# A change to a kernel

A Trainium2 kernel in raw Bass. Each change is traced through the code before it is run; then its result is given, and at the end why.

## The inputs

From the reference program:

~~~python
kernel_name = 'mk_early_fusion_d1_tok_img1024_r4_623484'
~~~

The reference program's inputs, by name, type and shape:

~~~text
x: float32 [64, 3, 96, 96]
txt: float32 [64, 32, 256]
L0_tok_W_lin: float32 [256, 768]
L0_tok_b_lin: float32 [256]
L0_tok_class_token: float32 [1, 1, 256]
L0_tok_position_embeddings: float32 [1, 37, 256]
L0_attn_w_qkv: float32 [256, 768]
L0_attn_w_out: float32 [256, 256]
L0_attn_b_out: float32 [256]
L0_ffn_norm1_w: float32 [256]
L0_ffn_Wq: float32 [256, 256]
L0_ffn_Wk: float32 [256, 64]
L0_ffn_Wv: float32 [256, 64]
L0_ffn_Wo: float32 [256, 256]
L0_ffn_norm2_w: float32 [256]
L0_ffn_router_w: float32 [256, 8]
L0_ffn_router_b: float32 [8]
L0_ffn_W1: float32 [8, 256, 1024]
L0_ffn_b1: float32 [8, 1024]
L0_ffn_W2: float32 [8, 256, 1024]
L0_ffn_b2: float32 [8, 1024]
L0_ffn_W3: float32 [8, 1024, 256]
L0_ffn_b3: float32 [8, 256]
~~~

## The kernel

This version passes the check below. Parts that the changes do not touch are left out, as marked.

~~~python
import numpy as np
import concourse.bass as bass
from concourse import mybir
from contextlib import ExitStack, contextmanager
F32 = mybir.dt.float32
BF16 = mybir.dt.bfloat16
U32 = mybir.dt.uint32
F32R = mybir.dt.float32r
ALU = mybir.AluOpType
ACT = mybir.ActivationFunctionType
AX = mybir.AxisListType
B = 64
D = 256
KC = D // 128
# ... lines 15 to 19 left out
SP_ = SEQ + 1
ROWS = B * SP_
NT = ROWS // 128
ET = (NPATCH + 2) // 2
NPAIR = (SEQ - 1) // 2
WT = NPAIR // 2
H = 16
HD = 16
G = 4
KV6 = 6
E = 8
FF = 1024
FC = FF // 128
WP = FC
W3P = 4
EARLY = 3
# ... lines 36 to 42 stand in the diff
ZR = 7
XC = D + 2
PAD = 128 * ZR
@contextmanager
def pairs(eng, lo, hi):
    with eng.Fori(0, (hi - lo) // 2) as p:
        yield 2 * p + lo
def each_tile(eng, lo, hi, body):
    body(lo, lo % 2)
    body(lo + 1, (lo + 1) % 2)
    end = lo + 2 + (hi - lo - 2) // 2 * 2
    with pairs(eng, lo + 2, end) as i:
        body(i, lo % 2)
        body(i + 1, (lo + 1) % 2)
    if end < hi:
        body(hi - 1, (hi - 1) % 2)
class Chain:
    def __init__(self, eng, sem, per_tile):
        self.eng, self.sem, self.per_tile, self.n = eng, sem, per_tile, per_tile
    def tile(self, i):
        assert self.n == self.per_tile
        self.base, self.n = i * self.per_tile, 0
    def __call__(self, ins):
        ins.then_inc(self.sem, 1)
        self.n += 1
        assert self.n <= self.per_tile
        self.eng.wait_ge(self.sem, self.base + self.n)
# ... lines 70 to 85 left out
def program(nc, xp, emb, txt, w_lin, w_qkv, w_out, b_out, cnt, ident_h, mask_h, rope_h,
            n1w, wq, wk, wv, wo, n2w, rw, rb, w1, b1, w2, b2, w3, b3, route_h, expert_h, out):
    ctx = ExitStack()
    def dram(name, shape):
        return nc.dram_tensor(name, shape, F32).ap()
# ... lines 91 to 93 left out
    xs_d = dram("xs_d", [MT * R, XC])
# ... lines 95 to 100 left out
    with ctx:
        def sb(name, shape, dt=F32):
            return ctx.enter_context(nc.sbuf_tensor(name, shape, dt))
        def carve(region, *shape):
            n = int(np.prod(shape[1:]))
            ap = region[0][0:shape[0], region[1]:region[1] + n]
            region[1] += n
            assert region[1] <= region[0].shape[-1]
            if len(shape) == 2:
                return ap
            names = "abcd"[:len(shape) - 1]
            return ap.rearrange(f"p ({' '.join(names)}) -> p {' '.join(names)}", **dict(zip(names, shape[1:])))
        def sem(name):
            return ctx.enter_context(nc.semaphore(name))
        bank = [ctx.enter_context(nc.psum_tensor(f"bank{i}", [128, 512], F32)) for i in range(8)]
        @contextmanager
        def over():
            with ExitStack() as own:
                yield lambda name, shape, dt=F32: own.enter_context(nc.sbuf_tensor(name, shape, dt))
        with over() as own:
            w12 = [own(f"w12_{s}", [128, 2 * KC, FF])[:] for s in range(2)]
            w3s = [own(f"w3s{s}", [128, FC, D])[:] for s in range(2)]
        with over() as own:
            w12l = [own(f"w12l{s}", [128, 2 * KC, FF], F32R)[:] for s in range(2)]
            w3l = [own(f"w3l{s}", [128, FC, D], F32R)[:] for s in range(2)]
            w12h = [own(f"w12h{s}", [128, 2 * KC, FF], F32R)[:] for s in range(2)]
            w3h = [own(f"w3h{s}", [128, FC, D], F32R)[:] for s in range(2)]
# ... lines 128 to 133 stand in the diff
        wqkv_sb = sb("wqkv_sb", [128, KC, 3 * D])
        wout_sb = sb("wout_sb", [128, KC, D])
        bout_sb = sb("bout_sb", [1, D])
        cnt_sb = sb("cnt_sb", [1, 3, 128])
        rope_sb = sb("rope_sb", [128, 2, SP_])
        n1w_sb = sb("n1w_sb", [128, 2])
        rope_e = sb("rope_e", [128, 2, SP_])
        rope_o = sb("rope_o", [128, 2, SP_])
        wq_sb = sb("wq_sb", [128, KC, 4, 128])
        wk_sb = sb("wk_sb", [128, KC, 128])
        wv_sb = sb("wv_sb", [128, KC, G * HD])
        wo_sb = sb("wo_sb", [128, KC, D])
        n2w_sb = sb("n2w_sb", [128, D])
        rw_sb = sb("rw_sb", [128, KC, E])
        rb_sb = sb("rb_sb", [128, E])
        mask_f = sb("mask_f", [SP_, SP_])
        mask_b = sb("mask_b", [SP_, G, SP_], BF16)
        ident_b = sb("ident_b", [128, 128], BF16)
# ... lines 152 to 160 stand in the diff
        s_const = sem("s_const")
        s_setup = sem("s_setup")
        s_zero = sem("s_zero")
        s_zeroed = sem("s_zeroed")
        s_fill = sem("s_fill")
        ab = [mem, 0]
        h_sb = carve(ab, 128, NT, D)
        u_sb = carve(ab, 128, NT, D)
        region_b = [mem, ab[1]]
        xin = [carve(ab, 128, PC, 128) for s in range(2)]
        erow = [sb(f"erow{s}", [4, 128 + D]) for s in range(2)]
# ... lines 172 to 176 left out
        qkv = [carve(ab, 128, 3 * D) for s in range(2)]
# ... lines 178 to 183 left out
        kvw = [carve(ab, 128, KV6, 2 * D) for s in range(2)]
        qw = [carve(ab, 128, 2, D) for s in range(2)]
        prod = carve(ab, 128, 2 * KV6 * D)
# ... lines 187 to 192 left out
        ow = [carve(ab, 128, 2, D) for s in range(2)]
# ... lines 194 to 196 left out
        ac = [carve(region_b, 128, 2, D) for s in range(2)]
        resc = [carve(region_b, 128, D) for s in range(2)]
        oT = [carve(ab, 128, D) for s in range(2)]
        usl = [carve(ab, 128, 2, D) for s in range(2)]
        lst = [sb(f"lst{s}", [128, 6]) for s in range(2)]
        lmv = [sb(f"lmv{s}", [128, 2]) for s in range(2)]
        lr = [sb(f"lr{s}", [128, 6]) for s in range(2)]
        l_tr, l_oT, l_mm, l_h1, l_mv, l_rs, l_u = (
            sem(n) for n in ("l_tr", "l_oT", "l_mm", "l_h1", "l_mv", "l_rs", "l_u"))
        l_st = [sem(f"l_st{s}") for s in range(2)]
        l_ch, l_cp = sem("l_ch"), sem("l_cp")
        xg = [carve(region_b, SP_, 2, D) for s in range(2)]
# ... lines 209 to 216 stand in the diff
        pT = [carve(region_b, SP_, G, SP_) for s in range(2)]
        rec = carve(region_b, SP_, 4, G)
        og = [carve(region_b, SP_, 2, D) for s in range(2)]
        b_in = [sem(f"b_in{s}") for s in range(2)]
# ... lines 221 to 227 stand in the diff
        ssq = [carve(region_b, 128, 1) for s in range(2)]
        r3 = [carve(region_b, 128, 2) for s in range(2)]
        x2 = [carve(region_b, 128, D) for s in range(2)]
        x2T = [carve(region_b, 128, D) for s in range(2)]
        lg_all = sb("lg_all", [128, NT, E])
        topv_all = sb("topv_all", [128, NT, 2])
        topi_all = sb("topi_all", [128, NT, 2])
        c_in = [sem(f"c_in{s}") for s in range(2)]
        c_tr, c_aT, c_mm, c_h2, c_sq, c_rs, c_x2, c_res, c_xtr, c_x2T, c_rt, c_lg = (
            sem(n) for n in ("c_tr", "c_aT", "c_mm", "c_h2", "c_sq", "c_rs", "c_x2", "c_res", "c_xtr", "c_x2T", "c_rt",
# ... lines 238 to 243 stand in the diff
        tinc = sb("tinc", [128, NT, E])
        slotv = sb("slotv", [128, NT, E])
        cmp = sb("cmp", [128, E, 36])
        ntile = sb("ntile", [128, E])
        tend = sb("tend", [128, E])
        base_e = sb("base_e", [128, E])
        ecmp = sb("ecmp", [1, MT, E])
        eidx = sb("eidx", [1, MT])
        eidx_u = sb("eidx_u", [1, MT], U32)
        slot_f = sb("slot_f", [128, 2, NT])
        wts = sb("wts", [128, 2, NT])
# ... lines 255 to 257 left out
        xsc = [carve(region_b, 128, 2, 2 * XC) for s in range(2)]
# ... lines 259 to 262 left out
        b1s = [carve(region_m, 128, FC) for s in range(2)]
        b2s = [carve(region_m, 128, FC) for s in range(2)]
        b3s = [carve(region_m, 128, D) for s in range(2)]
        xm = [carve(region_m, 128, 2, XC) for s in range(2)]
        sil = [carve(region_m, 128, R) for s in range(2)]
        hT = [carve(region_m, 128, R) for s in range(2)]
        ym = [carve(region_m, 128, 2, D) for s in range(2)]
# ... lines 270 to 283 left out
        def need(eng, s, v):
            if not (isinstance(v, int) and v <= 0):
                eng.wait_ge(s, v)
# ... lines 287 to 293 left out
        CONSTS = [(wout_sb[:], w_out), (bout_sb[:], b_out), (cnt_sb[:], cnt), (rope_sb[:], rope_h),
                  (n1w_sb[:], n1w), (wq_sb[:], wq), (wk_sb[:], wk), (wv_sb[:], wv), (wo_sb[:], wo),
                  (n2w_sb[:], n2w.partition_broadcast(128)), (rw_sb[:], rw),
                  (rb_sb[:], rb.partition_broadcast(128)), (mask_f[:], mask_h), (route_f[:], route_h),
                  (expc[:], expert_h)]
        @block.sync
        def _(sp):
# ... lines 301 to 328 left out
            for dst, src in FIRST[:2]:
                sp.dma_start(dst, src).then_inc(s_first, 16)
# ... lines 331 to 338 left out
            for dst, src in CONSTS:
                sp.dma_start(dst, src).then_inc(s_const, 16)
# ... lines 341 to 352 left out
            def step(j, s, normed, patches):
# ... lines 354 to 368 left out
                if not isinstance(j, int) or 2 <= j < 2 + MT * R // 128 // ZR:
                    sp.dma_start(xs_d[bass.ds((j - 2) * ZR * 128, ZR * 128), :].rearrange("(p r) n -> p r n", p=128),
# ... lines 371 to 388 left out
            with pairs(sp, 2, NGRP) as g:
                b_step(g, 0)
                b_step(g + 1, 1)
            store_b(NGRP - 2, 0)
            store_b(NGRP - 1, 1)
            stored(sp, b_st, 0, NGRP)
# ... lines 395 to 420 left out
            def load_w12(j, s):
                ex = expert(j)
                for n, w in enumerate((w1, w2)):
                    sp.dma_start(w12[s][:, n * KC:(n + 1) * KC, :],
# ... lines 425 to 459 left out
        def _(pe):
            psE = [bank[0][:, 0:D], bank[1][:, 0:D]]
            psT = [bank[2][:, 0:D], bank[3][:, 0:D]]
            psQ = [(bank[4], bank[5]), (bank[6], bank[7])]
            pe.wait_ge(s_first, 16 * len(FIRST))
            def transposes(dst, src):
                for c in range(KC):
                    last = pe.transpose(dst[:, c * 128:(c + 1) * 128], src[:, c * 128:(c + 1) * 128], ident[:])
# ... lines 468 to 480 left out
            def project(i, s):
                pe.wait_ge(a_xnT, i + 1)
                need(pe, a_qkv, i - 1)
                for n, (lo, hi) in enumerate(((0, 512), (512, 768))):
                    for c in range(KC):
                        last = pe.matmul(psQ[s][n][:, 0:hi - lo], xnT[s][:, c * 128:(c + 1) * 128],
                                         wqkv_sb[:, c, lo:hi], start=(c == 0), stop=(c == KC - 1))
# ... lines 488 to 508 left out
            def l_part(j, s):
# ... lines 510 to 515 left out
                for q in range(2):
                    pe.wait_ge(l_oT, 2 * j + q + 1)
                    need(pe, l_h1, 2 * j + q - 1)
                    for c in range(KC):
# ... lines 520 to 530 left out
                    turn(2 * j + 6 + n, n)
                for n in range(normed):
                    project(2 * j + 6 + n, n)
                for n in range(patches):
                    embed(2 * j + 8 + n, n)
            steps(pe, step)
            l_part(WT - 1, 0)
            pe.wait_ge(l_h1, NT - 1)
            pe.wait_ge(a_qkv, NT)
            pe.wait_ge(s_setup, 1)
            psA, psB, psO, psP = bank[:4]
            psX = psA
# ... lines 543 to 549 stand in the diff
                        last = pe.transpose(psX[:, o:o + SP_], xg[s][:, m, par:D:2], ident[0:SP_, 0:SP_])
                last.then_inc(b_xt, 1)
            def qkv_b(g, s):
                pe.wait_ge(b_rope, g + 1)
                for i in range(4):
                    ps = (psA, psB)[i // 2]
                    for c in range(KC):
                        pe.matmul(ps[:, (i % 2) * 2 * SP_:(i % 2 + 1) * 2 * SP_], wq_sb[:, c, i, :], xr[:, c, :],
                                  start=(c == 0), stop=(c == KC - 1))
                for c in range(KC):
                    pe.matmul(psA[:, 4 * SP_:6 * SP_], wk_sb[:, c, :], xr[:, c, :],
                              start=(c == 0), stop=(c == KC - 1))
                for m in range(2):
                    for c in range(KC):
                        last = pe.matmul(psB[0:SP_, 4 * SP_ + m * 64:4 * SP_ + (m + 1) * 64],
                                         xr[:, c, m * SP_:(m + 1) * SP_], wv_sb[:, c, :],
                                         start=(c == 0), stop=(c == KC - 1))
                last.then_inc(b_qkv, 1)
            def scores(g, s, u):
# ... lines 569 to 580 stand in the diff
                pe.wait_ge(b_e, n + 1)
                need(pe, b_pt, n)
                for gr in range(G):
                    last = pe.transpose(psP[0:SP_, gr * SP_:(gr + 1) * SP_], p_sb[u % 4][:, gr, :],
                                        ident[0:SP_, 0:SP_])
                last.then_inc(b_t, 1)
            def values(g, s, u):
                n = 8 * g + u
                pe.wait_ge(b_pt, n + 1)
                if u % 4 == 0:
                    need(pe, b_on, 2 * g + u // 4)
                for gr in range(G):
                    o = (u % 4 * G + gr) * (HD + 1)
                    last = pe.matmul(psO[0:SP_, o:o + HD + 1], pT[u % 2][:, gr, :], v1[s][:, u // 4, gr, :],
# ... lines 595 to 601 left out
            def group(g, s, first=False, last=False):
                for u in range(U):
# ... lines 604 to 612 left out
                    if u == X_TURN and not last:
                        x_turn(g + 1, 1 - s)
                    if u == PROJECT and not last:
# ... lines 616 to 618 left out
            with pairs(pe, 2, NGRP - 2) as g:
                group(g, 0)
                group(g + 1, 1)
            group(NGRP - 2, 0)
            group(NGRP - 1, 1, last=True)
            values(NGRP - 1, 1, U - 1)
            pe.wait_ge(b_on, 2 * NGRP)
            psXT = [bank[4][:, 0:D], bank[5][:, 0:D]]
            psL = [bank[6][:, 0:E], bank[7][:, 0:E]]
# ... lines 628 to 632 left out
            def c_project(i, s):
                pe.wait_ge(c_aT, i + 1)
                need(pe, c_h2, i - 1)
                for c in range(KC):
                    last = pe.matmul(psE[s], aT[s][:, c * 128:(c + 1) * 128], wo_sb[:, c, :],
                                     start=(c == 0), stop=(c == KC - 1))
# ... lines 639 to 643 left out
            def c_route(i, s):
                pe.wait_ge(c_x2T, i + 1)
                need(pe, c_lg, i - 1)
                for c in range(KC):
                    last = pe.matmul(psL[s], x2T[s][:, c * 128:(c + 1) * 128], rw_sb[:, c, :],
                                     start=(c == 0), stop=(c == KC - 1))
# ... lines 650 to 682 left out
            pe.matmul(bank[0][:, 0:NT * E], tri_b[:], om, start=True, stop=True)
            pe.matmul(bank[1][:, 0:NT * E], ones_b[:], om, start=True, stop=True).then_inc(d_cnt, 1)
            pe.wait_ge(d_slot, 1)
            psM = [bank[0], bank[1]]
            psH = [bank[2 + k] for k in range(4)]
            psY = [bank[6], bank[7]]
            def m_turn(j, s):
                pe.wait_ge(m_x[s], ((j - s) // 2 + 1) * 16 if isinstance(j, int) else (j - s) * 8 + 16)
                need(pe, m_xT, j - 1)
                for c in range(KC):
# ... lines 693 to 696 left out
            def three(ps, wh, wl, xh, xl):
                parts = [(c, w, x) for c in range(len(wh)) for w, x in ((wh, xh), (wh, xl), (wl, xh))]
                for q, (c, w, x) in enumerate(parts):
                    last = pe.matmul(ps, w[c], x[c],
                                     start=(q == 0), stop=(q == len(parts) - 1))
                return last
            def m_up(j, s):
                pe.wait_ge(m_xT, j + 1)
                for k in range(FC):
                    pe.wait_ge(m_wlo, WP * j + k + 1)
                    need(pe, m_hT, FC * j + k - 3)
                    for n in range(2):
                        wh, wl = ([w[s][:, n * KC + c, k * 128:(k + 1) * 128] for c in range(KC)]
                                  for w in (w12h, w12l))
                        xh, xl = ([x[:, c * R:(c + 1) * R] for c in range(KC)] for x in (xmh, xml))
                        last = three(psH[k % 4][:, n * R:(n + 1) * R], wh, wl, xh, xl)
                    last.then_inc(m_h, 1)
            def m_down(j, s):
                need(pe, m_yo, j - 1)
                pe.wait_ge(m_w3lo, W3P * (j + 1))
                for m in range(2):
                    parts = [(k, h, w) for k in range(FC) for h, w in ((hTh, w3h[s]), (hTh, w3l[s]), (hTl, w3h[s]))]
                    for q, (k, h, w) in enumerate(parts):
# ... lines 720 to 729 left out
            each_tile(pe, 0, MT - 1, m_step)
# ... lines 731 to 733 left out
        def _(act):
            psT = [bank[2][:, 0:D], bank[3][:, 0:D]]
            psE = [bank[0][:, 0:D], bank[1][:, 0:D]]
            def h0_out(i, s):
                act.wait_ge(a_emb, i + 1)
                apart(act)
                rows = slice(0, B if isinstance(i, int) and i == ET - 1 else 128)
                act.copy(h_sb[rows, bass.ds(i, 1), :].rearrange("p o n -> p (o n)"), psE[s][rows, :])\
# ... lines 742 to 748 left out
            def l_norm(i, s, dst):
# ... lines 750 to 754 left out
                act.activation(dst, h, ACT.Identity, bias=lr[s][:, 5:6], scale=lr[s][:, 3:4]).then_inc(l_u, 1)
# ... lines 756 to 759 left out
            def a_turned(i, s):
                act.wait_ge(a_tr, i + 1)
                need(act, a_mm, i - 1)
                act.copy(xnT[s][:], psT[s]).then_inc(a_xnT, 1)
            def qkv_out(i, s):
                act.wait_ge(a_mm, i + 1)
                need(act, a_st[s], (i - s) * 16)
                act.copy(qkv[s][:, 0:512], bank[4 + 2 * s][:, :])
                act.copy(qkv[s][:, 512:768], bank[5 + 2 * s][:, 0:D]).then_inc(a_qkv, 1)
# ... lines 769 to 796 left out
            def l_turned(i, q):
                act.wait_ge(l_tr, i + 1)
                need(act, l_mm, i - 1)
                act.copy(oT[q][:], psT[q]).then_inc(l_oT, 1)
# ... lines 801 to 815 left out
                    qkv_out(2 * j + 6 + n, n)
                for n in range(patches):
                    h0_out(2 * j + 8 + n, n)
            steps(act, step)
            l_turned(2 * WT - 2, 0)
            l_turned(2 * WT - 1, 1)
            l_norms(WT - 1, 0)
            act.wait_ge(l_st[1], 32 * (WT // 2))
            l_norm(NT - 1, 0, usl[1][:, 0])
            psA, psB = bank[0], bank[1]
            psP = bank[3]
# ... lines 827 to 837 stand in the diff
            def b_exp(g, u):
                n = 8 * g + u
                act.wait_ge(b_p, n + 1)
                p = p_sb[u % 4][:].rearrange("p g k -> p (g k)")
                act.activation(p, p, ACT.Exp, scale=float(HD) ** -0.5).then_inc(b_e, 1)
            def b_pT(g, u):
                n = 8 * g + u
                act.wait_ge(b_t, n + 1)
                need(act, b_pv, n - 1)
                act.copy(pT[u % 2][:].rearrange("p g k -> p (g k)"), psP[0:SP_, 0:CW]).then_inc(b_pt, 1)
            def b_group(g, s, first=False, last=False):
                for u in range(U):
# ... lines 850 to 857 left out
                    if u == KEEP and not last:
# ... lines 859 to 864 left out
            with pairs(act, 2, NGRP - 2) as g:
                b_group(g, 0)
                b_group(g + 1, 1)
            b_group(NGRP - 2, 0)
            b_group(NGRP - 1, 1, last=True)
            b_pT(NGRP - 1, U - 1)
            psXT = [bank[4][:, 0:D], bank[5][:, 0:D]]
            def c_aTe(i, s):
                act.wait_ge(c_tr, i + 1)
                need(act, c_mm, i - 1)
                act.copy(aT[s][:], psT[s]).then_inc(c_aT, 1)
# ... lines 876 to 880 left out
            def c_x2Te(i, s):
                act.wait_ge(c_x2, i + 1)
                apart(act)
                act.copy(u_sb[:, bass.ds(i, 1), :].rearrange("p o n -> p (o n)"), x2[s][:])
                act.wait_ge(c_xtr, i + 1)
                need(act, c_rt, i - 1)
                act.copy(x2T[s][:], psXT[s]).then_inc(c_x2T, 1)
# ... lines 888 to 905 left out
            def s_tile(i, s, q):
                rows = xsc[s][:, q].rearrange("p (k n) -> p k n", k=2)
                act.copy(rows[:, :, 0:D], u_sb[:, bass.ds(i, 1), :].to_broadcast([128, 2, D]))
                act.copy(rows[:, :, D:XC], meta[:, bass.ds(i, 1), :, :].rearrange("p o k n -> p (o k) n"))
                for k in range(2):
                    last = act.copy(idx[s][q][k][:], slot_f[:, k, bass.ds(i, 1)])
# ... lines 912 to 917 left out
            each_tile(act, 0, WT, s_pair)
            act.wait_ge(s_out[1], 64 * (WT // 2))
            s_tile(NT - 1, 1, 0)
            psM = [bank[0], bank[1]]
            def m_silu(j, s, k):
# ... lines 923 to 926 left out
                act.activation(sil[k % 2][:], bank[2 + k % 4][:, 0:R], ACT.Silu, bias=b1s[s][:, k:k + 1])\
                   .then_inc(m_sil, 1)
            def m_hhigh(j, k):
# ... lines 930 to 932 left out
                act.copy(hTh[:, k, :], hT[k % 2]).then_inc(m_hh, 1)
            def m_in(j, s):
                act.wait_ge(m_tr, j + 1)
                act.copy(xmh, psM[s][:, :]).then_inc(m_xh, 1)
            def w12_high(j, s, p):
                if p == 0:
                    act.wait_ge(m_w12[s], (j - s) * 16 + 32)
                cols = slice(p * FF // WP, (p + 1) * FF // WP)
                act.copy(w12h[s][:, :, cols], w12[s][:, :, cols]).then_inc(m_whi, 1)
            def w3_high(j, s, p):
                if p == 0:
                    act.wait_ge(m_w3[s], (j - s) * 8 + 16)
                rows = slice(p * FC // W3P, (p + 1) * FC // W3P)
                act.copy(w3h[s][:, rows, :], w3s[s][:, rows, :]).then_inc(m_w3hi, 1)
# ... lines 947 to 971 left out
            each_tile(act, 0, MT - 1, m_tile)
# ... lines 973 to 975 left out
        def _(pool):
# ... lines 977 to 980 left out
            ca = Chain(pool, a_cp, 2)
            def a_scale(i, s):
# ... lines 983 to 986 left out
                ca(nc.gpsimd.tensor_scalar(r1[s][:, 0:1], mv[s][:, 1:2], 1e-5, None, ALU.add))
                ca(nc.gpsimd.tensor_tensor(r1[s][:, 1:2], r1[s][:, 0:1], half[:, 0:1], ALU.pow))
                apart(pool)
                nc.gpsimd.tensor_scalar(r1[s][:, 2:3], r1[s][:, 1:2], mv[s][:, 0:1], -1.0, ALU.mult, ALU.mult)\
# ... lines 991 to 993 left out
            cl = Chain(pool, l_cp, 2)
            def l_scale(i, s):
# ... lines 996 to 999 left out
                nc.gpsimd.tensor_scalar(lr[s][:, 0:1], lmv[s][:, 1:2], 1e-5, None, ALU.add)
                cl(nc.gpsimd.tensor_scalar(lr[s][:, 1:2], lmv[s][:, 1:2], 1.0 + 1e-6, 1e-11, ALU.mult, ALU.add))
                cl(nc.gpsimd.tensor_tensor(lr[s][:, 2:4], lr[s][:, 0:2], half[:], ALU.pow))
                apart(pool)
                nc.gpsimd.tensor_scalar(lr[s][:, 4:6], lr[s][:, 2:4], lmv[s][:, 0:1], -1.0, ALU.mult, ALU.mult)\
                  .then_inc(l_rs, 1)
            cw = Chain(pool, w_cp, 2)
            def w_weights(j):
# ... lines 1008 to 1012 left out
                cw(g.tensor_tensor(smax[:], erec[:], expc[:, edge:edge + 2].unsqueeze(2).to_broadcast([128, 2, 32]),
                                   ALU.mult))
                cw(g.tensor_tensor(ew[:], ew[:], smax[:].unsqueeze(3).to_broadcast([128, 2, 32, 4]), ALU.mult))
                apart(pool)
                g.tensor_copy(w6[:, :, 0:2], ew[:, 0, :, 0:2])
                g.tensor_copy(w6[:, :, 4:6], ew[:, 1, :, 2:4])
                g.tensor_tensor(w6[:, :, 2:4], ew[:, 0, :, 2:4], ew[:, 1, :, 0:2], ALU.add).then_inc(w_wt, 1)
            def step(j, s, normed, patches):
                if isinstance(j, int) and j == 0:
                    pool.wait_ge(s_const, 16 * len(CONSTS))
                    nc.gpsimd.tensor_copy(zero[:, :, XC - 1], expc[:, pad_rows:pad_rows + ZR]).then_inc(s_fill, 1)
                for n in range(normed):
                    a_scale(2 * j + 6 + n, n)
                w_weights(j)
                if not (isinstance(j, int) and j < 1):
                    l_scale(2 * j - 2, 0)
                    l_scale(2 * j - 1, 1)
# ... lines 1030 to 1035 stand in the diff
                pool.wait_ge(c_sq, i + 1)
                need(pool, c_x2, i - 1)
                apart(pool)
                cc(nc.gpsimd.tensor_scalar(r3[s][:, 0:1], ssq[s][:], 1.0 / D, 1e-6, ALU.mult, ALU.add))
                nc.gpsimd.tensor_tensor(r3[s][:, 1:2], r3[s][:, 0:1], half[:, 0:1], ALU.pow).then_inc(c_rs, 1)
                need(pool, c_st[s], (i - s) * 8)
                apart(pool)
                nc.gpsimd.tensor_tensor(resc[s][:].unsqueeze(1), h2c[s][:].unsqueeze(1), h_sb[:, bass.ds(i, 1), :],
                                        ALU.add).then_inc(c_res, 1)
            each_tile(pool, 0, NT, c_tile)
            pool.wait_ge(d_slot, 1)
            pool.wait_ge(s_zeroed, 16 * (MT * R // 128 // ZR + 2))
            def s_tile(i, s, q):
                pool.wait_ge(s_row, i + 1)
                apart(pool)
                for k in range(2):
                    nc.gpsimd.indirect_dma_start(
                        out=xs_d[:, :], out_offset=bass.IndirectOffsetOnAxis(ap=idx[s][q][k][:], axis=0),
                        in_=xsc[s][:, q, k * XC:(k + 1) * XC], in_offset=None).then_inc(s_out[s], 16)
# ... lines 1055 to 1057 left out
            each_tile(pool, 0, WT, s_pair)
            s_tile(NT - 1, 1, 0)
            stored(pool, c_st, 0, NT)
            def m_rows(j, s):
# ... lines 1062 to 1065 left out
                for m in range(2):
                    nc.gpsimd.tensor_copy(idm[s][m][:], xm[s][:, m, XC - 1:XC])
                nc.gpsimd.tensor_copy(wm[s][:], xm[s][:, :, D]).then_inc(m_meta, 1)
            def m_add(j, s):
# ... lines 1070 to 1073 left out
                for m in range(2):
                    nc.gpsimd.indirect_dma_start(
                        out=out_f[:, :], out_offset=bass.IndirectOffsetOnAxis(ap=idm[s][m][:], axis=0),
                        in_=ym[s][:, m], in_offset=None, compute_op=ALU.add).then_inc(o_st[s], 16)
# ... lines 1078 to 1081 left out
            each_tile(pool, 0, MT - 1, m_step)
            m_add(MT - 1, 1)
        @block.vector
        def _(dve):
            v = nc.vector
            psE = [bank[0][:, 0:D], bank[1][:, 0:D]]
            ca = Chain(dve, a_ch, 1)
# ... lines 1089 to 1101 left out
            cl = Chain(dve, l_ch, 1)
# ... lines 1103 to 1108 left out
            def l_add(i, s):
# ... lines 1110 to 1112 left out
                v.tensor_tensor(h, psE[s].unsqueeze(1), h, ALU.add).then_inc(l_h1, 1)
# ... lines 1114 to 1116 left out
            cw = Chain(dve, w_ch, 6)
            def w_tile(j, s, l_adds, stats):
# ... lines 1119 to 1122 left out
                cw(v.tensor_tensor(pv, qw[s].unsqueeze(2).to_broadcast([128, 2, KV6, D]),
                                   kk.unsqueeze(1).to_broadcast([128, 2, KV6, D]), ALU.mult))
                cw(v.tensor_reduce(sc[:].rearrange("p q h k -> p q k h"),
                                   prod.rearrange("p (q k h d) -> p q k h d", q=2, k=KV6, h=H), AX.X, ALU.add))
                win = bass.AP(sc[:].tensor, sc[:].offset, [list(sc[:].ap[0]), [2, 2], [KV6, 32], [1, 4]])
                cw(v.tensor_reduce(smax[:], win, AX.X, ALU.max))
                v.tensor_tensor(ew[:], win, smax[:].unsqueeze(3).to_broadcast([128, 2, 32, 4]), ALU.subtract)\
# ... lines 1130 to 1132 left out
                cw(v.tensor_reduce(esum[:], ew[:], AX.X, ALU.add))
# ... lines 1134 to 1138 left out
                for q in range(2):
                    pq = prod[:, q * KV6 * D:(q + 1) * KV6 * D].rearrange("p (h d k) -> p h d k", h=H, d=HD)
                    vv = kvw[s][:, :, D:2 * D].rearrange("p k (h d) -> p h d k", h=H)
                    wv_ = w6[:, q * H:(q + 1) * H, :].unsqueeze(2).to_broadcast([128, H, HD, KV6])
                    last = v.tensor_tensor(pq, vv, wv_, ALU.mult)
                cw(last)
                v.tensor_reduce(ow[s][:].rearrange("p q n -> p (q n)"),
                                prod.rearrange("p (n k) -> p n k", k=KV6), AX.X, ALU.add).then_inc(w_o, 1)
# ... lines 1147 to 1153 left out
                def stats():
                    if isinstance(j, int) and j == 6:
                        dve.wait_ge(a_txt, 32)
                    for n in range(normed):
                        i = 2 * j + 6 + n
                        a_stats(i, n, i < ET if isinstance(j, int) else patches > 0)
                w_tile(j, s, l_adds, stats)
            steps(dve, step)
            l_add(2 * WT - 2, 0)
            l_add(2 * WT - 1, 1)
            cl.tile(NT - 1)
# ... lines 1165 to 1172 stand in the diff
            v.tensor_copy(tri_b[:], route_f[:, 0:128])
            v.tensor_copy(ones_b[:], route_f[:, 128:256])
            for n in range(2):
                v.tensor_scalar(rope_e[:, n, :], rope_sb[:, n, :], n1w_sb[:, 0:1], None, ALU.mult)
            v.tensor_scalar(rope_o[:, 0, :], rope_sb[:, 1, :], n1w_sb[:, 1:2], -1.0, ALU.mult, ALU.mult)
# ... lines 1178 to 1196 stand in the diff
                dve.wait_ge(b_s, 8 * g + u + 1)
                v.tensor_reduce(pmax[u % 4][:], scores(u), AX.X, ALU.max).then_inc(b_mx, 1)
            def b_sub(g, u):
                n = 8 * g + u
                dve.wait_ge(b_mx, n + 1)
                need(dve, b_t, n - 3)
                v.tensor_tensor(p_sb[u % 4][:], scores(u), pmax[u % 4][:].unsqueeze(2).to_broadcast([SP_, G, SP_]),
                                ALU.subtract).then_inc(b_p, 1)
            def b_norm(g, s, m):
                dve.wait_ge(b_pv, 8 * g + 4 * m + 4)
                if m == 0:
                    need(dve, b_st[s], (g - s) * 8)
                o4 = psO[0:SP_, 0:4 * G * (HD + 1)].rearrange("p (i g d) -> p i g d", i=4, g=G)
                v.reciprocal(rec[:], o4[:, :, :, HD]).then_inc(b_rc, 1)
                dve.wait_ge(b_rc, 2 * g + m + 1)
                dst = og[s][:, m, :].rearrange("p (g i d) -> p i g d", g=G, i=4)
# ... lines 1213 to 1218 stand in the diff
                    if u < U - 1:
                        b_max(g, u + 1)
                    elif not last:
                        b_max(g + 1, 0)
                    b_sub(g, u)
                    if u == 6:
                        b_norm(g, s, 0)
                    if u == 2 and not first:
# ... lines 1227 to 1232 stand in the diff
                b_group(g, 0)
                b_group(g + 1, 1)
            b_group(NGRP - 2, 0)
            b_group(NGRP - 1, 1, last=True)
            b_norm(NGRP - 1, 1, 1)
            psL = [bank[6][:, 0:E], bank[7][:, 0:E]]
            def c_h(i, s):
                dve.wait_ge(c_mm, i + 1)
                need(dve, c_res, i - 1)
                need(dve, c_x2, i - 1)
                v.tensor_tensor(h2c[s][:].unsqueeze(1), psE[s].unsqueeze(1), u_sb[:, bass.ds(i, 1), :], ALU.add)\
                 .then_inc(c_h2, 1)
            def c_norm(i, s):
# ... lines 1246 to 1248 left out
                v.scalar_tensor_tensor(x2[s][:], h2c[s][:], r3[s][:, 1:2], n2w_sb[:], ALU.mult, ALU.mult)\
                 .then_inc(c_x2, 1)
            def c_logits(i, s):
                dve.wait_ge(c_rt, i + 1)
                v.tensor_tensor(lg_all[:, bass.ds(i, 1), :], psL[s].unsqueeze(1), rb_sb[:].unsqueeze(1), ALU.add)\
# ... lines 1254 to 1260 left out
            each_tile(dve, 1, NT, c_step)
# ... lines 1262 to 1264 left out
            cd = Chain(dve, d_ch, 64)
# ... lines 1266 to 1268 left out
            reverse = expc[:, rev:rev + E].unsqueeze(1).to_broadcast(per_expert)
            for k in range(2):
                cd(v.tensor_reduce(topv_all[:, :, k], lg_all[:], AX.X, ALU.max))
                cd(v.tensor_tensor(slotv[:], lg_all[:], topv_all[:, :, k].unsqueeze(2).to_broadcast(per_expert),
                                   ALU.is_equal))
                cd(v.tensor_tensor(slotv[:], slotv[:], reverse, ALU.mult))
                cd(v.tensor_reduce(topi_all[:, :, k], slotv[:], AX.X, ALU.max))
                cd(v.tensor_tensor(oh[:, k], reverse, topi_all[:, :, k].unsqueeze(2).to_broadcast(per_expert),
                                   ALU.is_equal))
                if k == 0:
                    cd(v.scalar_tensor_tensor(lg_all[:], oh[:, 0], -3.0e38, lg_all[:], ALU.mult, ALU.add))
            v.tensor_tensor(om_b[:], oh[:, 0], oh[:, 1], ALU.add).then_inc(d_oh, 1)
            v.tensor_tensor(tdiff[:], topv_all[:, :, 1], topv_all[:, :, 0], ALU.subtract).then_inc(d_w, 1)
            dve.wait_ge(d_w, 2)
            cd(v.tensor_scalar(wts[:, 1], tdiff[:], 1.0, None, ALU.add))
            cd(v.reciprocal(wts[:, 0], wts[:, 1]))
            cd(v.tensor_tensor(wts[:, 1], wts[:, 0], tdiff[:], ALU.mult))
            dve.wait_ge(d_cnt, 1)
            cd(v.tensor_copy(tcnt[:], bank[1][:, 0:NT * E].rearrange("p (t e) -> p t e", e=E)))
            for e in range(E):
                cd(v.tensor_tensor_scan(tinc[:, :, e], route_f[:, 128:128 + NT], tcnt[:, :, e], 0.0, ALU.mult, ALU.add))
            cd(v.tensor_tensor(cmp[:], tinc[:, NT - 1, :].unsqueeze(2).to_broadcast([128, E, 36]),
                               expc[:, E:E + 36].unsqueeze(1).to_broadcast([128, E, 36]), ALU.is_gt))
            cd(v.tensor_reduce(ntile[:], cmp[:], AX.X, ALU.add))
            cd(v.tensor_tensor_scan(tend[:], route_f[:, 128:128 + E], ntile[:], 0.0, ALU.mult, ALU.add))
            cd(v.tensor_tensor(base_e[:], tend[:], ntile[:], ALU.subtract))
            cd(v.tensor_scalar(base_e[:], base_e[:], float(R), None, ALU.mult))
            cd(v.tensor_tensor(ecmp[:], expc[0:1, E + 36:E + 36 + MT].unsqueeze(2).to_broadcast([1, MT, E]),
                               tend[0:1, :].unsqueeze(1).to_broadcast([1, MT, E]), ALU.is_ge))
            cd(v.tensor_reduce(eidx[:], ecmp[:], AX.X, ALU.add))
            v.tensor_scalar(eidx_u[:], eidx[:], float(E - 1), None, ALU.min).then_inc(d_exp, 1)
            cd(v.tensor_tensor(slotv[:], bank[0][:, 0:NT * E].rearrange("p (t e) -> p t e", e=E), tinc[:], ALU.add))
            cd(v.tensor_tensor(slotv[:], slotv[:], tcnt[:], ALU.subtract))
            cd(v.tensor_tensor(slotv[:], slotv[:], base_e[:].unsqueeze(1).to_broadcast([128, NT, E]), ALU.add))
            for k in range(2):
                cd(v.tensor_tensor(oh[:, k], oh[:, k], slotv[:], ALU.mult))
                cd(v.tensor_reduce(slot_f[:, k], oh[:, k], AX.X, ALU.add))
            for k in range(2):
                cd(v.tensor_copy(meta[:, :, k, 0], wts[:, k]))
                cd(v.tensor_copy(meta[:, :, k, 1], expc[:, row_numbers:row_numbers + NT]))
            dve.sem_inc(d_slot, 1)
            psM = [bank[0], bank[1]]
            def rest(dst, whole, high):
                return v.tensor_tensor(dst, whole, high.bitcast(F32), ALU.subtract)
# ... lines 1313 to 1323 left out
            def m_hidden(j, s, k):
                dve.wait_ge(m_sil, FC * j + k + 1)
                need(dve, m_hl, FC * j + k - 1)
                v.scalar_tensor_tensor(hT[k % 2], bank[2 + k % 4][:, R:2 * R], b2s[s][:, k:k + 1],
                                       sil[k % 2][:], ALU.add, ALU.mult).then_inc(m_hT, 1)
# ... lines 1329 to 1331 left out
            def m_yout(j, s):
# ... lines 1333 to 1335 left out
                v.tensor_tensor(ym[s][:], bank[6 + s][:, :].rearrange("p (m n) -> p m n", m=2),
                                b3s[s][:].unsqueeze(1).to_broadcast([128, 2, D]), ALU.add).then_inc(m_yo, 1)
# ... lines 1338 to 1356 left out
            each_tile(dve, 0, MT - 1, m_tile)
            m_tile(MT - 1, 1, last=True)
            m_yout(MT - 1, 1)
def kernel(**inputs):
    import concourse.bacc as _bacc
    from concourse.bass_utils import run_bass_kernel_spmd as _run
    f = np.float32
    g = {k: np.asarray(v) for k, v in inputs.items()}
    def order(tiles):
        return [4 * (i // 2) + i % 2 + 2 * h if i < NT - 1 else i * 2 + h for i in range(tiles) for h in range(2)]
    x = g["x"].reshape(B, 3, 6, 16, 6, 16).transpose(2, 4, 1, 3, 5, 0).reshape(NPATCH, PATCH, B)
    xp = np.zeros((2 * ET + 2, PATCH, B), f)
    xp[1:1 + NPATCH] = x
    xp = xp[order(ET)].reshape(ET, 2, PC, 128, B).transpose(0, 3, 2, 1, 4).reshape(ET, 128, PC, 128)
    sel = np.zeros((ET, 4, 2, B), f)
# ... lines 1372 to 1375 left out
    pos = np.zeros((2 * ET + 2, D), f)
    pos[:1 + NPATCH] = g["L0_tok_position_embeddings"][0]
    rows = np.zeros((ET, 4, D), f)
    rows[:, 0:2] = pos[order(ET)].reshape(ET, 2, D)
    rows[:, 2] = g["L0_tok_b_lin"]
    rows[:, 3] = g["L0_tok_class_token"][0, 0]
    emb = np.concatenate([sel.reshape(ET, 4, 128), rows], 2)
    tx = np.zeros((SP_, B, D), f)
    tx[1 + NPATCH:SEQ] = g["txt"].transpose(1, 0, 2)
    tx = tx[order(NT)[2 * (ET - 1):]].reshape(NT - ET + 1, 128, D).transpose(1, 0, 2)
    def chunks(w):
        return np.ascontiguousarray(w.reshape(-1, 128, w.shape[-1]).transpose(1, 0, 2))
    cnt = np.full((1, 3, 2, B), 2.0, f)
    cnt[:, 0, 0] = cnt[:, 2, 1] = 1.0
    theta = (f(1.0) / np.power(f(10000.0), np.arange(128, dtype=f) / f(128))).astype(f)
# ... lines 1391 to 1406 stand in the diff
    arrays = [
        ("xp", xp), ("emb", emb), ("txt", tx),
        ("w_lin", chunks(g["L0_tok_W_lin"].T)), ("w_qkv", chunks(g["L0_attn_w_qkv"])),
        ("w_out", chunks(g["L0_attn_w_out"])), ("b_out", g["L0_attn_b_out"].reshape(1, D)),
        ("cnt", cnt.reshape(1, 3, 128)), ("ident_h", np.eye(128, dtype=f)),
        ("mask_h", np.triu(np.full((SP_, SP_), MASK, f), k=1)), ("rope_h", rope),
        ("n1w", np.ascontiguousarray(g["L0_ffn_norm1_w"].reshape(128, 2))),
        ("wq", wq.reshape(128, KC, 4, 128)), ("wk", wk.reshape(128, KC, 128)),
        ("wv", chunks(g["L0_ffn_Wv"])), ("wo", chunks(g["L0_ffn_Wo"])), ("n2w", g["L0_ffn_norm2_w"]),
        ("rw", chunks(g["L0_ffn_router_w"])), ("rb", g["L0_ffn_router_b"]),
        ("w1", g["L0_ffn_W1"]), ("b1", np.ascontiguousarray(g["L0_ffn_b1"].reshape(E, FC, 128).transpose(0, 2, 1))),
        ("w2", g["L0_ffn_W2"]), ("b2", np.ascontiguousarray(g["L0_ffn_b2"].reshape(E, FC, 128).transpose(0, 2, 1))),
        ("w3", g["L0_ffn_W3"]), ("b3", g["L0_ffn_b3"]),
        ("route_h", np.concatenate([np.triu(np.ones((128, 128), f), k=1), np.ones((128, 128), f)], 1)),
        ("expert_h", consts),
# ... lines 1422 to 1424 left out
    for name, a in arrays:
        a = np.ascontiguousarray(a)
        feeds[f"in_{name}"] = a
        args.append(nc.dram_tensor(f"in_{name}", a.shape, mybir.dt.from_np(a.dtype), kind="ExternalInput").ap())
# ... lines 1429 to 1431 left out
    rows = r.results[0]["out_rows"][:ROWS].reshape(SP_, B, D)
    return np.ascontiguousarray(rows[np.argsort(order(NT))][:SEQ].transpose(1, 0, 2))
~~~

## The check

Each version is built for the chip and then run in the instruction-level simulator with its race detector on. The run must end, and the outputs must be finite and agree with the reference within bounds. A version can fail by a data race, a semaphore race, a deadlock, NaN or inf, wrong values, a read of memory that it has not written, or a refusal by the build. The simulator fills memory that was never written with NaN and refuses most reads of bytes that still belong to an earlier tile.

## Change 1, to the kernel above

~~~diff
--- before.py
+++ after.py
@@ -36,7 +36,7 @@
 R = 256
 MT = (2 * ROWS + E * (R - 1)) // R
 NGRP = B // 2
-X_TURN, ROTATE, PROJECT, KEEP = 0, 2, 2, 3
+X_TURN, ROTATE, PROJECT, KEEP, LOWS = 0, 2, 2, 3, 4
 U = 8
 CW = G * SP_
 MASK = -1.0e9
@@ -128,6 +128,12 @@
             xmh, xml = (own(f"xm{n}", [128, KC * R], F32R)[:] for n in "hl")
             hTh, hTl = (own(f"hT{n}", [128, FC, R], F32R)[:] for n in "hl")
             m_cols = 4 * 3 * KC * FF + 2 * KC * R + 2 * FC * R
+        with over() as own:
+            own("below", [128, 34880 - 7 * 4 * 2 * SP_])
+            qh = own("qh", [128, 4, 2 * SP_], F32R)
+            qs = [own(f"qs{s}", [128, 4, 2 * SP_], F32R) for s in range(2)]
+            kbh = [own(f"kbh{s}", [128, 2, G, SP_], F32R) for s in range(2)]
+            kbl = [own(f"kbl{s}", [128, 2, G, SP_], F32R) for s in range(2)]
         mem = sb("mem", [128, 34880])
         ident = sb("ident", [128, 128])
         wl_sb = sb("wl_sb", [128, PC, D])
@@ -152,9 +158,10 @@
         route_f = sb("route_f", [128, 256])
         tri_b = sb("tri_b", [128, 128], BF16)
         ones_b = sb("ones_b", [128, 128], BF16)
-        expc = sb("expc", [128, E + 36 + 48 + 6 + E + ZR + NT])
+        expc = sb("expc", [128, E + 36 + 48 + 6 + E + ZR + NT + 1])
         rev = E + 36 + 48 + 6
         pad_rows, row_numbers = rev + E, rev + E + ZR
+        lows = row_numbers + NT
         zero = sb("zero", [128, ZR, XC])
         half = sb("half", [128, 2])
         s_first = sem("s_first")
@@ -209,8 +216,6 @@
         ra = carve(region_b, 128, 2, 2 * SP_)
         rb_ = carve(region_b, 128, 2, 2 * SP_)
         xr = carve(region_b, 128, KC, 2 * SP_)
-        qT = [carve(region_b, 128, 4, 2 * SP_) for s in range(2)]
-        kbd = [carve(region_b, 128, 2, G, SP_) for s in range(2)]
         v1 = [carve(region_b, SP_, 2, G, HD + 1) for s in range(2)]
         pmax = [carve(region_b, SP_, G) for s in range(4)]
         p_sb = [carve(region_b, SP_, G, SP_) for s in range(4)]
@@ -221,7 +226,8 @@
         b_xt, b_rope, b_qkv, b_qe, b_s, b_p, b_e, b_t, b_pt, b_pv, b_on = (
             sem(n) for n in ("b_xt", "b_rope", "b_qkv", "b_qe", "b_s", "b_p", "b_e", "b_t", "b_pt", "b_pv", "b_on"))
         b_st = [sem(f"b_st{s}") for s in range(2)]
-        b_ch, b_mx, b_rc = sem("b_ch"), sem("b_mx"), sem("b_rc")
+        b_mx, b_rc = sem("b_mx"), sem("b_rc")
+        b_qh, b_xs, b_ql = sem("b_qh"), sem("b_xs"), sem("b_ql")
         aT = [carve(region_b, 128, D) for s in range(2)]
         h2c = [carve(region_b, 128, D) for s in range(2)]
         sq = carve(region_b, 128, D)
@@ -238,6 +244,7 @@
                              "c_lg"))
         c_st = [sem(f"c_st{s}") for s in range(2)]
         c_ch, c_cp = sem("c_ch"), sem("c_cp")
+        assert region_b[1] <= 34880 - 7 * 4 * 2 * SP_
         oh = sb("oh", [128, 2, NT, E])
         om_b = sb("om_b", [128, NT, E], BF16)
         tcnt = sb("tcnt", [128, NT, E])
@@ -543,7 +550,8 @@
             psS = bank[4:]
             def x_turn(g, s):
                 pe.wait_ge(b_in[s], ((g - s) // 2 + 1) * 16 if isinstance(g, int) else (g - s) * 8 + 16)
-                need(pe, b_qe, 2 * g)
+                need(pe, b_qe, g)
+                need(pe, b_ql, g)
                 for par in range(2):
                     for m in range(2):
                         o = par * 2 * SP_ + m * SP_
@@ -569,12 +577,16 @@
                 n = 8 * g + u
                 m, i = u // 4, u % 4
                 if u == 0:
-                    pe.wait_ge(b_qe, 2 * g + 2)
+                    pe.wait_ge(b_qe, g + 1)
+                    pe.wait_ge(b_ql, g + 1)
                 need(pe, b_p, n - 3)
                 ps = psS[u % 4][0:SP_, 0:CW]
                 pe.matmul(ps, ident_b[0:SP_, 0:SP_], mask_b[:].rearrange("p g k -> p (g k)"),
                           start=True, stop=False, skip_group_check=True)
-                pe.matmul(ps, qT[s][:, i, m * SP_:(m + 1) * SP_], kbd[s][:, m].rearrange("p g k -> p (g k)"),
+                q = qs[s][:, i, m * SP_:(m + 1) * SP_]
+                pe.matmul(ps, q, kbh[s][:, m].rearrange("p g k -> p (g k)"),
+                          start=False, stop=False, skip_group_check=True)
+                pe.matmul(ps, q, kbl[s][:, m].rearrange("p g k -> p (g k)"),
                           start=False, stop=True, skip_group_check=True).then_inc(b_s, 1)
             def p_turn(g, u):
                 n = 8 * g + u
@@ -827,11 +839,12 @@
             def b_evac(g, s):
                 act.wait_ge(b_qkv, g + 1)
                 need(act, b_pv, U * (g - 1))
-                act.copy(qT[s][:, 0:2, :].rearrange("p i t -> p (i t)"), psA[:, 0:4 * SP_])
+                need(act, b_ql, g)
+                act.copy(qh[:, 0:2, :].rearrange("p i t -> p (i t)"), psA[:, 0:4 * SP_])
                 for gr in range(G):
                     rows = slice(32 * gr, 32 * gr + 32)
-                    act.copy(kbd[s][rows, :, gr, :], psA[rows, 4 * SP_:6 * SP_].rearrange("p (m t) -> p m t", m=2))
-                act.copy(qT[s][:, 2:4, :].rearrange("p i t -> p (i t)"), psB[:, 0:4 * SP_]).then_inc(b_qe, 1)
+                    act.copy(kbh[s][rows, :, gr, :], psA[rows, 4 * SP_:6 * SP_].rearrange("p (m t) -> p m t", m=2))
+                act.copy(qh[:, 2:4, :].rearrange("p i t -> p (i t)"), psB[:, 0:4 * SP_]).then_inc(b_qh, 1)
                 act.copy(v1[s][:, :, :, 0:HD],
                          psB[0:SP_, 4 * SP_:4 * SP_ + 2 * G * HD].rearrange("p (m g d) -> p m g d", m=2, g=G))\
                    .then_inc(b_qe, 1)
@@ -1030,6 +1043,11 @@
             steps(pool, step)
             for i in range(NT - 3, NT):
                 l_scale(i, i % 2)
+            def b_join(g, s):
+                pool.wait_ge(b_xs, 2 * g + 2)
+                need(pool, b_qkv, g)
+                nc.gpsimd.tensor_tensor(xr[:], ra[:], rb_[:], ALU.add).then_inc(b_rope, 1)
+            each_tile(pool, 0, NGRP, b_join)
             cc = Chain(pool, c_cp, 1)
             def c_tile(i, s):
                 cc.tile(i)
@@ -1165,8 +1183,9 @@
             l_stats(NT - 1, 0)
             v.memset(v1[0][:], 1.0)
             v.memset(v1[1][:], 1.0)
-            v.memset(kbd[0][:], 0.0)
-            v.memset(kbd[1][:], 0.0)
+            for s in range(2):
+                v.memset(kbh[s][:].bitcast(F32), 0.0)
+                v.memset(kbl[s][:].bitcast(F32), 0.0)
             for g in range(G):
                 v.tensor_copy(mask_b[:, g, :], mask_f[:])
             v.tensor_copy(ident_b[:], ident[:])
@@ -1178,19 +1197,28 @@
             v.tensor_scalar(rope_o[:, 1, :], rope_sb[:, 0, :], n1w_sb[:, 1:2], None, ALU.mult)
             dve.drain().then_inc(s_setup, 1)
             dve.wait_ge(s_setup, 1)
-            psX, psO, psS = bank[0], bank[2], bank[4:]
-            cr = Chain(dve, b_ch, 2)
+            psX, psA, psB, psO, psS = bank[0], bank[0], bank[1], bank[2], bank[4:]
             def b_rotate(g, s):
-                cr.tile(g)
                 dve.wait_ge(b_xt, g + 1)
+                need(dve, b_rope, g)
                 shape = [128, 2, 2, SP_]
                 for n, (dst, tab) in enumerate(((ra, rope_e), (rb_, rope_o))):
                     src = psX[:, n * 2 * SP_:(n + 1) * 2 * SP_].rearrange("p (m t) -> p m t", m=2)
-                    cr(v.tensor_tensor(dst[:].rearrange("p c (m t) -> p c m t", m=2),
-                                       src.unsqueeze(1).to_broadcast(shape),
-                                       tab[:].unsqueeze(2).to_broadcast(shape), ALU.mult))
-                need(dve, b_qkv, g)
-                v.tensor_tensor(xr[:], ra[:], rb_[:], ALU.add).then_inc(b_rope, 1)
+                    v.tensor_tensor(dst[:].rearrange("p c (m t) -> p c m t", m=2),
+                                    src.unsqueeze(1).to_broadcast(shape),
+                                    tab[:].unsqueeze(2).to_broadcast(shape), ALU.mult).then_inc(b_xs, 1)
+            def b_low(g, s):
+                dve.wait_ge(b_qh, g + 1)
+                for n, ps in enumerate((psA, psB)):
+                    v.scalar_tensor_tensor(qs[s][:, 2 * n:2 * n + 2, :].rearrange("p i t -> p (i t)"),
+                                           qh[:, 2 * n:2 * n + 2, :].rearrange("p i t -> p (i t)").bitcast(F32),
+                                           expc[:, lows:lows + 1], ps[:, 0:4 * SP_], ALU.mult, ALU.add)
+                for gr in range(G):
+                    rows = slice(32 * gr, 32 * gr + 32)
+                    last = v.tensor_tensor(kbl[s][rows, :, gr, :],
+                                           psA[rows, 4 * SP_:6 * SP_].rearrange("p (m t) -> p m t", m=2),
+                                           kbh[s][rows, :, gr, :].bitcast(F32), ALU.subtract)
+                last.then_inc(b_ql, 1)
             def scores(u):
                 return psS[u % 4][0:SP_, 0:CW].rearrange("p (g k) -> p g k", g=G)
             def b_max(g, u):
@@ -1213,6 +1241,7 @@
                 v.tensor_tensor(dst, o4[:, :, :, 0:HD], rec[:].unsqueeze(3).to_broadcast([SP_, 4, G, HD]),
                                 ALU.mult).then_inc(b_on, 1)
             b_rotate(0, 0)
+            b_low(0, 0)
             b_max(0, 0)
             def b_group(g, s, first=False, last=False):
                 for u in range(U):
@@ -1227,6 +1256,8 @@
                         b_norm(g - 1, 1 - s, 1)
                     if u == ROTATE and not last:
                         b_rotate(g + 1, 1 - s)
+                    if u == LOWS and not last:
+                        b_low(g + 1, 1 - s)
             b_group(0, 0, first=True)
             b_group(1, 1)
             with pairs(dve, 2, NGRP - 2) as g:
@@ -1391,16 +1422,17 @@
     ang = theta[:, None] * np.arange(SP_, dtype=f)[None]
     rope = np.stack([np.cos(ang), np.sin(ang)], 1).astype(f)
     wq = np.zeros((128, KC, 4, G, 32), f)
-    wq[..., :HD] = g["L0_ffn_Wq"].reshape(KC, 128, G, 4, HD).transpose(1, 0, 3, 2, 4)
+    wq[..., :HD] = wq[..., HD:] = g["L0_ffn_Wq"].reshape(KC, 128, G, 4, HD).transpose(1, 0, 3, 2, 4)
     wk = np.zeros((128, KC, G, 32), f)
-    wk[..., :HD] = g["L0_ffn_Wk"].reshape(KC, 128, G, HD).transpose(1, 0, 2, 3)
-    consts = np.zeros((128, E + 36 + 48 + 6 + E + ZR + NT), f)
+    wk[..., :HD] = wk[..., HD:] = g["L0_ffn_Wk"].reshape(KC, 128, G, HD).transpose(1, 0, 2, 3)
+    consts = np.zeros((128, E + 36 + 48 + 6 + E + ZR + NT + 1), f)
     consts[:, :E] = np.arange(E)
     consts[:, E:E + 36] = R * np.arange(36)
     consts[:, E + 36:E + 84] = np.arange(48)
     consts[:, E + 90:2 * E + 90] = E - np.arange(E)
     consts[:, 2 * E + 90:2 * E + 90 + ZR] = ROWS + np.arange(PAD).reshape(128, ZR)
-    consts[:, 2 * E + 90 + ZR:] = np.arange(128)[:, None] + 128 * np.arange(NT)
+    consts[:, 2 * E + 90 + ZR:-1] = np.arange(128)[:, None] + 128 * np.arange(NT)
+    consts[:, -1] = np.where(np.arange(128) % 32 < HD, 0.0, -1.0)
     consts[:, E + 84:E + 90] = 1.0
     consts[:B, E + 84] = 0.0
     consts[B:, E + 89] = 0.0
~~~

### Trace

1. Hunks in order.
- Constants: adds LOWS = 4.
- Overlay: a dummy "below", then qh, qs[2], kbh[2], kbl[2] in F32R, at the addresses that `mem` takes afterwards.
- expc: one more column, at `lows`.
- region_b: loses qT and kbd.
- Semaphores: b_ch goes; b_qh, b_xs and b_ql arrive. An assert bounds region_b.
- PE: x_turn and scores have new waits on b_qe and b_ql; scores has three matmuls.
- ACT b_evac: writes qh and kbh, increments b_qh, then copies v1 and increments b_qe.
- Pool: new b_join makes xr.
- DVE setup: memsets of kbh and kbl.
- DVE: b_rotate without the add; new b_low, called at u = 4 and in the prologue.
- Host: wq and wk duplicated into rows 16..31 of each 32; a lows column of 0 / -1.

2. Sizes. NPATCH is 36 from the 6 x 6 reshape. The final `l_norm(NT - 1, ...)` after tile 2*WT - 1 implies NT = 2*WT + 1. SP_ is printed only through other names; SP_ = 70 fits NT = 35, WT = 17, MT = (8960 + 2040)//256 = 42, and MT*R/128 = 84, divisible by ZR = 7. Each new buffer has 8*70 = 560 columns, seven make 3920, and "below" has 30960. Columns of `mem`: qh 30960..31520, qs 31520..32640, kbh[0] 32640..33200, kbh[1] 33200..33760, kbl[0] 33760..34320, kbl[1] 34320..34880.

3. Does the new assert hold? h_sb and u_sb take 2*35*256 = 17920. Printed region_b carves up to the assert are ac 1024, resc 512, xg 1024, ra/rb_/xr 840, v1 272, pmax 16, p_sb 1120, pT 560, rec 16, og 1024, aT 512, h2c 512, sq 256, ssq and r3 6, x2 512, x2T 512, in all 8718. The end is 26638 against 30960, so region_b keeps clear of the overlay.

4. What else lies at 30960..34880? The `ab` carves of the first phase also start at 17920, and they are not bounded by the new assert. Printed ones: xin 2*6*128 = 1536, qkv 1536, kvw 6144, qw 1024, prod 3072, ow 1024, oT 512, usl 1024, total 15872. The end is at least 33792, and carve's own assert keeps it at most 34880. Some carves may stand in left-out lines, but usl is the last printed one. If nothing follows it, usl[1] starts between 33280 and 34368 and takes 512 columns.
At one extreme usl[1] is 33280..33792, inside kbh[1] and kbl[0]; at the other 34368..34880, inside kbl[1]. Any total between gives an overlap too.

5. Who still uses usl[1] when kbh and kbl are cleared? DVE setup reads `l_stats(NT - 1, 0)`, then the v1 memsets, then
`v.memset(kbh[s][:].bitcast(F32), 0.0)` and `v.memset(kbl[s][:].bitcast(F32), 0.0)`.
No wait stands between l_stats and these. ACT ends the phase with
`act.wait_ge(l_st[1], 32 * (WT // 2))` and `l_norm(NT - 1, 0, usl[1][:, 0])`, whose activation writes dst and increments l_u. Its scale and bias are lr[s], made by Pool's l_scale(NT - 1) from lmv, the statistics of this very l_stats. The ACT write therefore comes after the statistics, through two more engines, while the memset follows on DVE directly.

6. Could something order them? The removed kbd memsets had no wait either, but kbd lay near column 21300, among early `ab` buffers, well below usl. The ACT wait on l_st covers earlier stores only. PE's `pe.wait_ge(s_setup, 1)` holds PE, not ACT's l_norm, and no printed DVE line before the memset waits on l_u or on the store of usl. So the memset races with the activation into usl[1][:, 0] and with the reads that store it. If the activation lands last, normalised values replace zeros in the off-diagonal blocks.

7. PSUM in the new path. After `.then_inc(b_qh, 1)` ACT goes on to `act.copy(v1[s]..., psB[0:SP_, 4 * SP_:...])`. DVE b_low waits only for b_qh, g + 1, and its second scalar_tensor_tensor reads psB[:, 0:4*SP_]. Is the ACT copy ordered before it? Its increment is b_qe, which b_low does not wait for. Group 0: b_qh = 1 releases DVE; it reads psA first and then psB, with ACT's v1 copy possibly in flight on the same bank, quadrants 0 to 2. The Trainium skill states that ScalarE and VectorE reads of one bank × quadrant collide, reads against reads included, even at disjoint columns. This is a second unordered pair, and it repeats in every group.

8. Waits of the new semaphores. x_turn for g = 1 needs b_qe >= 1 and b_ql >= 1, so psA is free for rewriting. b_qe now rises once per group, matching g and g + 1. b_xs rises twice, and b_join waits for 2, 4, ..., 64. b_rotate waits on b_rope >= g before rewriting ra and rb_. b_join waits on b_qkv >= g before rewriting xr. The counts close.

9. Deadlock? In group g, DVE u = 2 rotates for g + 1, Pool joins, PE projects, ACT evacuates at KEEP = 3, and DVE reaches b_low at u = 4 having supplied what precedes it. b_evac needs b_ql >= g, supplied one group before. No printed cycle.

10. Operands and values. Each b_low instruction has one PSUM and one SBUF tensor, within the one-PSUM-input rule. Rows below 16 of each 32 give 0*qh + q; the others give q - qh. With kbh and kbl both duplicated, the products sum to the fuller dot product. The column `consts[:, -1]` is filled with 0 and -1. Pool's b_join touches only SBUF.

11. Forecast. The setup memset against the last usl[1] write is met first and is unordered under the printed waits; the psB double read follows in the first group. Both are accesses that nothing orders. Wrong attention values would be a consequence, but the race detector is expected to stop the run before any comparison.

Verdict before the run: it fails with a data race (chance of passing: 6 in 100).

### Result

The version failed with a data race.

~~~text
RaceCondition: Single-core race (core 0)
WRITE(kbh0) without proper synchronization with prior op READ(mem) that updates l_st0 to 240, but this WRITE only waited on l_st0 >= 224. The prior op is SDMA packets on HWDGE queue of SP (qSPDynamicHW) engines 0,1,2,3,4,5,6,7,8,9,10,11,12,13,14,15 (#238 on engine 0).
Prior Instruction I-621 :  SP DMACopy out=[dt.float32@us_d_set+917504:[[256, 64], [16384, 2], [1, 256]]] in=[dt.float32@mem_set+32768:[[34880, 64], [256, 2], [1, 256]]] queue=qSPDynamicHW mode=Copy oob_is_err=True cce_op=AluOpType.bypass single_packet=False ant_dge_precooked=False  update:S[l_st0]+=16
Current Instruction I-7853 : DVE Memset out=[dt.float32@kbh0_set:[[560, 128], [1, 560]]] mode=Const constant=0 
~~~

## Trying a fix

Steps 4 to 6 found this fault; the prior I-621 stores usl[0], at columns 32768 to 33280, raising l_st0 to 240, while Memset I-7853 knows only 224. kbh[0] starts at 32640. Ending the overlay at 32768 clears usl; step 7's psB pair gets a wait.

~~~diff
--- before.py
+++ after.py
@@ -130,5 +130,5 @@
             m_cols = 4 * 3 * KC * FF + 2 * KC * R + 2 * FC * R
         with over() as own:
-            own("below", [128, 34880 - 7 * 4 * 2 * SP_])
+            own("below", [128, 32768 - 7 * 4 * 2 * SP_])
             qh = own("qh", [128, 4, 2 * SP_], F32R)
             qs = [own(f"qs{s}", [128, 4, 2 * SP_], F32R) for s in range(2)]
@@ -245,5 +245,5 @@
         c_st = [sem(f"c_st{s}") for s in range(2)]
         c_ch, c_cp = sem("c_ch"), sem("c_cp")
-        assert region_b[1] <= 34880 - 7 * 4 * 2 * SP_
+        assert region_b[1] <= 32768 - 7 * 4 * 2 * SP_
         oh = sb("oh", [128, 2, NT, E])
         om_b = sb("om_b", [128, NT, E], BF16)
@@ -1210,4 +1210,5 @@
             def b_low(g, s):
                 dve.wait_ge(b_qh, g + 1)
+                dve.wait_ge(b_qe, g + 1)
                 for n, ps in enumerate((psA, psB)):
                     v.scalar_tensor_tensor(qs[s][:, 2 * n:2 * n + 2, :].rearrange("p i t -> p (i t)"),
~~~

The overlay now spans 28848 to 32768, over prod, ow and oT, whose last uses DVE has passed through l_add(2 * WT - 1, 1). The printed region_b end of 26638 fits the assert. b_qe follows b_qh directly in ACT, so the new wait closes no cycle. The likely remaining risk is a left-out user of those columns, such as an early load into region_m, or wrong F32R values. Chance of passing: 82 in 100.

The patched version passed the check.

The run bears out that ending the overlay at 32768 cures the race, and the patch keeps every part of the change; the patched version was not run on a chip. The psB wait was not tested alone; it gives up the overlap of `b_low` with the v1 copy. That DVE "has passed" the last uses of ow and oT is a guess at left-out lines of `l_add`. The assert still bounds neither usl nor xsc, which ends at 28702.

## Why change 1 failed

The rule, from the message, is that a write must be ordered after a pending read of its bytes, here a DMA read. Before the change kbd, at 22440..23560 within kvw, lay far below usl, so its unawaited memsets met no pending store.

A chip could be harmed: the overlap is in the code and nothing holds DVE back for the DMA, so zeros could go to us_d (not run).

The trace in hindsight. Steps 4 to 6 decided it: the overlay falls on usl, whose later stores the DVE memset does not await. The pair reported is another one, the SP store of usl[0]; steps 4 and 5 followed only usl[1]. The result makes step 4's minimum, 33792, the exact end of usl.

Step 6 is false in "kbd lay near column 21300": 17920 + 2560 + 840 = 21320 is where qT started, and kbd followed 1120 later.

Step 9 leaned on left-out lines around KEEP. Step 7's psB collision is not in the patched version: `b_low` there also waits on b_qe, which rises after the v1 copy. No run reported that pair.

To carry over. When new buffers are laid over a region by fixed offset, list every earlier tenant of those columns, including staging buffers with DMA stores still pending, and find the wait that orders the first write, even a memset, after them; an assert on one carve list does not bound the other list over the same bytes.
